# Splitting normalise-and-transpose into three interleaved steps that hold row slots between them, and adding empty steps to the routing and output pipelines

A Trainium2 kernel in raw Bass, reviewed for correctness before it was run.

## The reference

~~~python
import numpy as np
import jax
import jax.numpy as jnp
def _softmax(x, axis=-1):
    return jax.nn.softmax(x, axis=axis)
def _gelu(x):
    return jax.nn.gelu(x, approximate=True)
def _silu(x):
    return jax.nn.silu(x)
def _sigmoid(x):
    return jax.nn.sigmoid(x)
def _layernorm(x, axis=-1, eps=1e-05):
    m = jnp.mean(x, axis=axis, keepdims=True)
    v = jnp.var(x, axis=axis, keepdims=True)
    return (x - m) / jnp.sqrt(v + eps)
def _scatter_add(tgt, idx, src, axis=0):
    return tgt.at[idx].add(src)
def _segment_sum(src, seg, n):
    return jax.ops.segment_sum(src, seg, n)
kernel_name = 'mk_flamingo_gated_d2_seqx_r4_31cd4d'
def setup_inputs(seed: int=0):
    np.random.seed(seed)
    _w = jnp.asarray
    def _rec_inputs():
        import jax
        import jax.numpy as jnp
        _rk = jax.random.key(seed)
        x = 7.22e-05 + 1 * jax.random.normal(jax.random.fold_in(_rk, 1), (8, 512, 256), jnp.float32)
        _lenS = 512 - jax.random.randint(jax.random.fold_in(_rk, 7), (8,), 0, max(1, 512 // 4) + 1, jnp.int32)
        _lenS2 = 64 - jax.random.randint(jax.random.fold_in(_rk, 8), (8,), 0, max(1, 64 // 4) + 1, jnp.int32)
        _ctx_1024P = jax.random.normal(jax.random.fold_in(_rk, 11), (8, 16, 256), jnp.float32)
        _ctx_1024c = jax.random.dirichlet(jax.random.fold_in(_rk, 511), 0.3 * jnp.ones((16,), jnp.float32), (8, 64))
        _ctx_1024t = jnp.einsum('bsk,bkd->bsd', _ctx_1024c, _ctx_1024P)
        _ctx_1024t = _ctx_1024t * jax.lax.rsqrt(jnp.mean(jnp.square(_ctx_1024t)) + 1e-12) * 0.953939
        ctx_1024 = 4.13588e-05 + 0.999923 * (_ctx_1024t + 0.3 * jax.random.normal(jax.random.fold_in(_rk, 611), (8, 64, 256), jnp.float32))
        fside_BxSxS2_0 = -1.47943e-05 + 1.00017 * jax.random.normal(jax.random.fold_in(_rk, 12), (8, 512, 64), jnp.float32)
        _validS = jnp.arange(512)[None, :] < _lenS[:, None]
        _validS2 = jnp.arange(64)[None, :] < _lenS2[:, None]
        _causal = jnp.tril(jnp.ones((512, 512), dtype=bool))
        mask_BxS_ff1 = jnp.where(jnp.ones((8, 512), dtype=bool), 1.0, 0.0).astype(jnp.float32)
        mask_BxS2_ik0 = jnp.where(jnp.broadcast_to(_validS2[:, :], (8, 64)), 0, 1).astype(jnp.int32)
        _g = jax.random.normal(jax.random.fold_in(_rk, 9001), (2, 2), jnp.float32)
        _g = jnp.sign(_g) * jnp.maximum(jnp.abs(_g), 1.0) + (_g == 0) * 1.0
        g_xattn = _g[0]
        g_ffn = _g[1]
        return (x, ctx_1024, fside_BxSxS2_0, mask_BxS_ff1, mask_BxS2_ik0, g_xattn, g_ffn)
    x, ctx_1024, fside_BxSxS2_0, mask_BxS_ff1, mask_BxS2_ik0, g_xattn, g_ffn = _rec_inputs()
    def _L0_xattn_setup():
        import jax, jax.numpy as jnp
        import numpy as np
        D = 256
        key = jax.random.key(seed)
        ks = jax.random.split(key, 13)
        B, S, d = (4, 512, D)
        inp = {'q_in': jax.random.normal(ks[0], (B, S, d), jnp.float32), 'k_in': jax.random.normal(ks[1], (B, S, d), jnp.float32), 'v_in': jax.random.normal(ks[2], (B, S, d), jnp.float32), 'phi_risk': jax.random.normal(ks[3], (B, S, S), jnp.float32), 'phi_prio': jax.random.normal(ks[4], (B, S, S), jnp.float32), 'phi_impl': jax.random.normal(ks[5], (B, S, S), jnp.float32), 'Wq': jax.random.normal(ks[6], (d, d), jnp.float32) / np.sqrt(d), 'bq': jax.random.normal(ks[7], (d,), jnp.float32) * 0.01, 'Wk': jax.random.normal(ks[8], (d, d), jnp.float32) / np.sqrt(d), 'bk': jax.random.normal(ks[9], (d,), jnp.float32) * 0.01, 'Wv': jax.random.normal(ks[10], (d, d), jnp.float32) / np.sqrt(d), 'bv': jax.random.normal(ks[11], (d,), jnp.float32) * 0.01, 'beta_risk': jnp.float32(0.1), 'beta_prio': jnp.float32(0.1), 'beta_impl': jnp.float32(0.1)}
        return inp
    _L0_xattn_all = _L0_xattn_setup()
    _L0_xattn_in = {k: v for k, v in _L0_xattn_all.items() if k in ('Wq', 'bq', 'Wk', 'bk', 'Wv', 'bv', 'beta_risk', 'beta_prio', 'beta_impl')}
    del _L0_xattn_all
    def _L0_ffn_setup():
        import jax, jax.numpy as jnp
        import numpy as np
        B, S, H, I, E_ROUTED, TOP_K = (8, 512, 256, 512, 8, 2)
        def _expert(x, Wg, Wu, Wd):
            return jax.nn.silu(x @ Wg.T) * (x @ Wu.T) @ Wd.T
        key = jax.random.key(seed)
        ks = jax.random.split(key, 9)
        s = 0.02
        return {'x': jax.random.normal(ks[0], (B, S, H), dtype=jnp.float32), 'Wg_s': jax.random.normal(ks[1], (I, H), dtype=jnp.float32) * s, 'Wu_s': jax.random.normal(ks[2], (I, H), dtype=jnp.float32) * s, 'Wd_s': jax.random.normal(ks[3], (H, I), dtype=jnp.float32) * s, 'Wg': jax.random.normal(ks[4], (E_ROUTED, I, H), dtype=jnp.float32) * s, 'Wu': jax.random.normal(ks[5], (E_ROUTED, I, H), dtype=jnp.float32) * s, 'Wd': jax.random.normal(ks[6], (E_ROUTED, H, I), dtype=jnp.float32) * s, 'Wr': jax.random.normal(ks[7], (E_ROUTED, H), dtype=jnp.float32) * s, 'rb': jnp.zeros((E_ROUTED,), dtype=jnp.float32)}
    _L0_ffn_all = _L0_ffn_setup()
    _L0_ffn_in = {k: v for k, v in _L0_ffn_all.items() if k in ('Wg_s', 'Wu_s', 'Wd_s', 'Wg', 'Wu', 'Wd', 'Wr', 'rb')}
    del _L0_ffn_all
    def _L1_xattn_setup():
        import jax, jax.numpy as jnp
        import numpy as np
        B, F, T, D = (8, 64, 32, 256)
        NEG = -1e+30
        key = jax.random.key(seed)
        ks = jax.random.split(key, 10)
        s = 1.0 / np.sqrt(D)
        return {'features': jax.random.normal(ks[0], (B, F, D), jnp.float32), 'masks': jnp.ones((B, F), jnp.float32), 'textual_features': jax.random.normal(ks[1], (B, T, D), jnp.float32), 'q_masks': jax.random.randint(ks[2], (B, T), 0, 2, jnp.int32), 'Ws': jax.random.normal(ks[3], (D, D), jnp.float32) * s, 'W': jax.random.normal(ks[4], (D, D), jnp.float32) * s, 'w': jax.random.normal(ks[5], (D, 1), jnp.float32) * s, 'b': jax.random.normal(ks[6], (1, D), jnp.float32) * s, 'Wcw': jax.random.normal(ks[7], (1, D), jnp.float32) * s, 'bcw': jnp.zeros((1,), jnp.float32), 'Wcb': jax.random.normal(ks[8], (1, D), jnp.float32) * s, 'bcb': jnp.zeros((1,), jnp.float32)}
    _L1_xattn_all = _L1_xattn_setup()
    _L1_xattn_in = {k: v for k, v in _L1_xattn_all.items() if k in ('Ws', 'W', 'w', 'b', 'Wcw', 'bcw', 'Wcb', 'bcb')}
    del _L1_xattn_all
    def _L1_ffn_setup():
        import jax, jax.numpy as jnp
        import numpy as np
        B, S, D_IN, D_OUT = (16, 1024, 256, 256)
        ACT_BITS = 8
        QB = float(2 ** (ACT_BITS - 1) - 1)
        key = jax.random.key(seed)
        k1, k2, k3 = jax.random.split(key, 3)
        x = jax.random.normal(k1, (B, S, D_IN), dtype=jnp.float32)
        ternary_weight = jax.random.randint(k2, (D_OUT, D_IN), 0, 3, dtype=jnp.int32)
        bias = jax.random.normal(k3, (D_OUT,), dtype=jnp.float32)
        act_scale = (jnp.max(jnp.abs(x)) / QB).astype(jnp.float32)
        return {'x': x, 'ternary_weight': ternary_weight, 'bias': bias, 'act_scale': act_scale}
    _L1_ffn_all = _L1_ffn_setup()
    _L1_ffn_in = {k: v for k, v in _L1_ffn_all.items() if k in ('ternary_weight', 'bias', 'act_scale')}
    del _L1_ffn_all
    return {'x': x, 'ctx_1024': ctx_1024, 'fside_BxSxS2_0': fside_BxSxS2_0, 'mask_BxS_ff1': mask_BxS_ff1, 'mask_BxS2_ik0': mask_BxS2_ik0, 'g_xattn': g_xattn, 'g_ffn': g_ffn, 'L0_xattn_Wq': _L0_xattn_in['Wq'], 'L0_xattn_bq': _L0_xattn_in['bq'], 'L0_xattn_Wk': _L0_xattn_in['Wk'], 'L0_xattn_bk': _L0_xattn_in['bk'], 'L0_xattn_Wv': _L0_xattn_in['Wv'], 'L0_xattn_bv': _L0_xattn_in['bv'], 'L0_xattn_beta_risk': _L0_xattn_in['beta_risk'], 'L0_xattn_beta_prio': _L0_xattn_in['beta_prio'], 'L0_xattn_beta_impl': _L0_xattn_in['beta_impl'], 'L0_ffn_Wg_s': _L0_ffn_in['Wg_s'], 'L0_ffn_Wu_s': _L0_ffn_in['Wu_s'], 'L0_ffn_Wd_s': _L0_ffn_in['Wd_s'], 'L0_ffn_Wg': _L0_ffn_in['Wg'], 'L0_ffn_Wu': _L0_ffn_in['Wu'], 'L0_ffn_Wd': _L0_ffn_in['Wd'], 'L0_ffn_Wr': _L0_ffn_in['Wr'], 'L0_ffn_rb': _L0_ffn_in['rb'], 'L1_xattn_Ws': _L1_xattn_in['Ws'], 'L1_xattn_W': _L1_xattn_in['W'], 'L1_xattn_w': _L1_xattn_in['w'], 'L1_xattn_b': _L1_xattn_in['b'], 'L1_xattn_Wcw': _L1_xattn_in['Wcw'], 'L1_xattn_bcw': _L1_xattn_in['bcw'], 'L1_xattn_Wcb': _L1_xattn_in['Wcb'], 'L1_xattn_bcb': _L1_xattn_in['bcb'], 'L1_ffn_ternary_weight': _L1_ffn_in['ternary_weight'], 'L1_ffn_bias': _L1_ffn_in['bias'], 'L1_ffn_act_scale': _L1_ffn_in['act_scale']}
def reference(x, ctx_1024, fside_BxSxS2_0, mask_BxS_ff1, mask_BxS2_ik0, g_xattn, g_ffn, L0_xattn_Wq, L0_xattn_bq, L0_xattn_Wk, L0_xattn_bk, L0_xattn_Wv, L0_xattn_bv, L0_xattn_beta_risk, L0_xattn_beta_prio, L0_xattn_beta_impl, L0_ffn_Wg_s, L0_ffn_Wu_s, L0_ffn_Wd_s, L0_ffn_Wg, L0_ffn_Wu, L0_ffn_Wd, L0_ffn_Wr, L0_ffn_rb, L1_xattn_Ws, L1_xattn_W, L1_xattn_w, L1_xattn_b, L1_xattn_Wcw, L1_xattn_bcw, L1_xattn_Wcb, L1_xattn_bcb, L1_ffn_ternary_weight, L1_ffn_bias, L1_ffn_act_scale):
    import jax
    import jax.numpy as jnp
    def _L0_xattn_ref(q_in, k_in, v_in, phi_risk, phi_prio, phi_impl, Wq, bq, Wk, bk, Wv, bv, beta_risk, beta_prio, beta_impl):
        import jax, jax.numpy as jnp
        import numpy as np
        D = 256
        d = q_in.shape[-1]
        scale = jnp.asarray(d, q_in.dtype) ** (-0.5)
        Q = q_in @ Wq.T + bq
        K = k_in @ Wk.T + bk
        V = v_in @ Wv.T + bv
        att = jnp.einsum('bsd,btd->bst', Q, K) * scale
        att = att + beta_risk * phi_risk + beta_prio * phi_prio - beta_impl * phi_impl
        w = jax.nn.softmax(att, axis=-1)
        return jnp.einsum('bst,btd->bsd', w, V)
    def _L0_ffn_ref(x, Wg_s, Wu_s, Wd_s, Wg, Wu, Wd, Wr, rb):
        import jax, jax.numpy as jnp
        import numpy as np
        B, S, H, I, E_ROUTED, TOP_K = (8, 512, 256, 512, 8, 2)
        def _expert(x, Wg, Wu, Wd):
            return jax.nn.silu(x @ Wg.T) * (x @ Wu.T) @ Wd.T
        shared = _expert(x, Wg_s, Wu_s, Wd_s)
        logits = jnp.einsum('bsh,eh->bse', x, Wr) + rb
        probs = jax.nn.sigmoid(logits)
        scores, idx = jax.lax.top_k(probs, TOP_K)
        cw = (jax.nn.one_hot(idx, E_ROUTED, dtype=x.dtype) * scores[..., None]).sum(-2)
        out = shared
        for e in range(E_ROUTED):
            out = out + cw[..., e:e + 1] * _expert(x, Wg[e], Wu[e], Wd[e])
        return out
    def _L1_xattn_ref(features, masks, textual_features, q_masks, Ws, W, w, b, Wcw, bcw, Wcb, bcb):
        import jax, jax.numpy as jnp
        import numpy as np
        B, F, T, D = (8, 64, 32, 256)
        NEG = -1e+30
        txt_proj = jnp.einsum('btd,de->bte', textual_features, Ws)
        feat_proj = jnp.einsum('bfd,de->bfe', features, W)
        h = jnp.tanh(txt_proj[:, None, :, :] + feat_proj[:, :, None, :] + b[None, None, :, :][..., 0, :])
        rho = jnp.einsum('bftd,d->bft', h, w[:, 0])
        qm = q_masks.astype(jnp.float32)
        rho = rho + (1.0 - qm)[:, None, :] * NEG
        att = jax.nn.softmax(rho, axis=-1)
        txt_h = jnp.einsum('bft,btd->bfd', att, textual_features)
        w_s = jnp.tanh(jnp.einsum('bfd,od->bfo', txt_h, Wcw) + bcw)
        b_s = jnp.tanh(jnp.einsum('bfd,od->bfo', txt_h, Wcb) + bcb)
        return w_s * features + b_s
    def _L1_ffn_ref(x, ternary_weight, bias, act_scale):
        import jax, jax.numpy as jnp
        import numpy as np
        B, S, D_IN, D_OUT = (16, 1024, 256, 256)
        ACT_BITS = 8
        QB = float(2 ** (ACT_BITS - 1) - 1)
        scale = jnp.maximum(act_scale, 1e-05)
        x_int = jnp.clip(jnp.round(x / scale), -QB, QB)
        x_dq = jnp.nan_to_num(x_int * scale, nan=0.0, posinf=10000.0, neginf=-10000.0)
        w = ternary_weight.astype(jnp.float32) - 1.0
        return jnp.einsum('bsi,oi->bso', x_dq, w) + bias
    x = x + jnp.tanh(g_xattn[0]) * _L0_xattn_ref(_layernorm(x, axis=-1), ctx_1024, ctx_1024, fside_BxSxS2_0, fside_BxSxS2_0, fside_BxSxS2_0, L0_xattn_Wq, L0_xattn_bq, L0_xattn_Wk, L0_xattn_bk, L0_xattn_Wv, L0_xattn_bv, L0_xattn_beta_risk, L0_xattn_beta_prio, L0_xattn_beta_impl)
    x = x + jnp.tanh(g_ffn[0]) * _L0_ffn_ref(_layernorm(x, axis=-1), L0_ffn_Wg_s, L0_ffn_Wu_s, L0_ffn_Wd_s, L0_ffn_Wg, L0_ffn_Wu, L0_ffn_Wd, L0_ffn_Wr, L0_ffn_rb)
    x = x + jnp.tanh(g_xattn[1]) * _L1_xattn_ref(_layernorm(x, axis=-1), mask_BxS_ff1, ctx_1024, mask_BxS2_ik0, L1_xattn_Ws, L1_xattn_W, L1_xattn_w, L1_xattn_b, L1_xattn_Wcw, L1_xattn_bcw, L1_xattn_Wcb, L1_xattn_bcb)
    x = x + jnp.tanh(g_ffn[1]) * _L1_ffn_ref(_layernorm(x, axis=-1), L1_ffn_ternary_weight, L1_ffn_bias, L1_ffn_act_scale)
    return x
_drawn_inputs = setup_inputs
def setup_inputs(seed=0):
    import zlib
    import numpy as np
    out = dict(_drawn_inputs(seed))
    spreads = {'g_ffn': (-1.0, 0.2), 'L0_ffn_rb': (0.0, 0.7)}
    factors = {'fside_BxSxS2_0': 3.773,
     'L0_xattn_bq': 8.0,
     'L0_xattn_bk': 64.0,
     'L0_xattn_bv': 4.536,
     'L0_ffn_Wg_s': 2.756,
     'L0_ffn_Wu_s': 2.667,
     'L0_ffn_Wg': 3.221,
     'L0_ffn_Wu': 3.203,
     'L0_ffn_Wd': 3.2,
     'L0_ffn_Wr': 3.554,
     'L1_xattn_Ws': 5.735,
     'L1_xattn_W': 8.0,
     'L1_xattn_w': 3.781,
     'L1_xattn_b': 59.547}
    for name, (base, spread) in spreads.items():
        noise = np.random.default_rng([zlib.crc32(name.encode()), seed]).standard_normal(out[name].shape)
        drawn = base * np.exp(spread * noise) if base else spread * noise
        out[name] = jnp.asarray(drawn.astype(out[name].dtype))
    for name, factor in factors.items():
        out[name] = (out[name] * factor).astype(out[name].dtype)
    return out
~~~

## The kernel before

This version passed the check below.

Parts that the change does not touch are left out, as marked.

~~~python
from contextlib import ExitStack
import concourse.bass as bass
from concourse import mybir
F32 = mybir.dt.float32
BF16 = mybir.dt.bfloat16
I32 = mybir.dt.int32
U32 = mybir.dt.uint32
ALU = mybir.AluOpType
ACT = mybir.ActivationFunctionType
AX = mybir.AxisListType.X
P = 128
LN_EPS = 1e-5
NEG = -1e30
MIN_SCALE = 1e-5
QMAX = 127.0
ROUND = 1.5 * 2 ** 23
FLT_MAX = 3.4028234e38
BIAS_EVERY = 4
GROUPS = [[0], [1, 2], [3, 4], [5, 6], [7]]
class Lane:
    def __init__(self, sem):
        self.sem, self.count, self.ops, self.seen, self.last = sem, 0, [], {}, None
    def wait(self, *tokens):
        for sem, value in tokens:
            if self.seen.get(sem.name, 0) < value:
                self.seen[sem.name] = value
                self.ops.append(lambda e, s=sem, v=value: e.wait_ge(s, v))
    def do(self, instruction, *after):
        self.wait(*after)
        self.count += 1
        self.ops.append(lambda e: instruction(e).then_inc(self.sem, 1))
        self.last = (self.sem, self.count)
        return self.last
    def then(self, instruction, *after):
        return self.do(instruction, self.last, *after)
    def quiet(self, instruction):
        self.ops.append(instruction)
    def dma(self, transfer, gate, *after):
        self.wait(*after)
        gate.count += 16
        self.ops.append(lambda e: transfer(e).then_inc(gate.sem, 16))
        return (gate.sem, gate.count)
class Gate:
    def __init__(self, sem):
        self.sem, self.count = sem, 0
    def token(self):
        return (self.sem, self.count)
class Slot:
    def __init__(self, ap, gate=None, pool_gate=None):
        self.ap, self.gate, self.pool_gate, self.free, self.ready = ap, gate, pool_gate, [], None
    def take(self):
        assert self.free is not None, "taken before its last user gave it back"
        tokens, self.free = self.free, None
        return tokens
class Ring:
    def __init__(self, slots):
        self.slots, self.at = slots, -1
    def next(self):
        for _ in self.slots:
            self.at += 1
            slot = self.slots[self.at % len(self.slots)]
            if slot.free is not None:
                return slot
        assert False, "all slots are held"
def merge(*lists):
    keyed = [((i + 0.5) / len(l), n, i, s) for n, l in enumerate(lists) for i, s in enumerate(l)]
    return [s for _, _, _, s in sorted(keyed, key=lambda k: k[:3])]
def build(nc, a):
    B, S, D = a["x"].shape
    T = a["fside"].shape[2]
    E, _, I = a["WgT"].shape
    DC, IC, ST = D // P, I // P, S // P
    BT = B * T
    SCALE = float(D) ** -0.5
    EW = 2 * DC * I + IC * D
    GT = [len(g) * ST for g in GROUPS]
    RT = [2 * n + E - 1 for n in GT]
    NTM, RTM = max(GT), max(RT)
    assert sum(GROUPS, []) == list(range(B)) and D == 2 * P and T == 64 and S == 512 and I == 512
    ctx = ExitStack()
    with ctx:
        def sb(name, shape, dt=F32):
            return ctx.enter_context(nc.sbuf_tensor(name, shape, dt))
        def sem(name):
            return ctx.enter_context(nc.semaphore(name))
        def gate(name):
            return Gate(sem(name))
        expert_w = sb("expert_w", [P, E, EW])
        shared_w = sb("shared_w", [P, EW])
        stream = Ring([Slot(sb(f"x{i}", [P, ST, D]), gate(f"s_x{i}")) for i in range(6)])
        normT = Slot(sb("normT", [P, DC * S]))
        featT = [Slot(sb(f"featT{c}", [P, S])) for c in range(DC)]
        normed = Ring([Slot(sb(f"normed{i}", [P, D]), gate(f"s_normed{i}"), gate(f"s_scatter{i}")) for i in range(4)])
        wide = Ring([Slot(sb(f"wide{i}", [P, 1024])) for i in range(4)])
        attn_work, out_work = Slot(sb("attn_work", [P, 1024])), Slot(sb("out_work", [P, 1024]))
        act = Ring([Slot(sb(f"act{i}", [P, I])) for i in range(2)])
        actT = Slot(sb("actT", [P, I]))
        rows_in = Ring([Slot(sb(f"rows_in{i}", [P, D]), gate(f"s_rows_in{i}")) for i in range(2)])
        rowsT = Ring([Slot(sb(f"rowsT{i}", [P, D])) for i in range(2)])
        rows_out = Ring([Slot(sb(f"rows_out{i}", [P, D]), gate(f"s_rows_out{i}")) for i in range(2)])
        picked = Ring([Slot(sb(f"picked{i}", [P, D]), gate(f"s_picked{i}")) for i in range(3)])
# ... lines 102 to 110 left out
        maskadd = sb("maskadd", [P, BT])
        mulw = sb("mulw", [P, BT])
        addw = sb("addw", [P, BT])
        lin_bias = sb("lin_bias", [P, D])
        pick_w = sb("pick_w", [P, DC, 63])
        row_qb = sb("row_qb", [1, BT])
        row_bv = sb("row_bv", [1, D])
        row_rb = sb("row_rb", [1, E])
        ident = sb("ident", [P, P])
        identb = sb("identb", [P, P], BF16)
        before = sb("before", [P, P])
# ... lines 122 to 129 left out
        ln = {k: dict(stats=sb(f"ln_{k}_stats", [P, ST, 6]), mv=sb(f"ln_{k}_mv", [P, NTM, 2]),
                      var=sb(f"ln_{k}_var", [P, ST]), r=sb(f"ln_{k}_r", [P, NTM]),
                      t=sb(f"ln_{k}_t", [P, ST])) for k in ("att", "moe0", "moe1", "mix0", "mix1", "lin")}
        sm = {k: sb(f"sm_{k}", [P, ST]) for k in ("amax", "asum", "rmax", "rsum", "ws", "bs", "A", "B", "t")}
        prob = sb("prob", [P, NTM, E])
# ... lines 135 to 146 left out
        banks = [Slot(ctx.enter_context(nc.psum_tensor(f"bank{i}", [P, 512], F32))) for i in range(8)]
# ... lines 148 to 150 left out
        rows_dram = [nc.dram_tensor(f"rows_by_expert{g}", (RTM * P, D), F32, kind="Internal").ap() for g in range(2)]
        norm_dram = nc.dram_tensor("norm_rows", (NTM, P, D), F32, kind="Internal").ap()
        outs_dram = [nc.dram_tensor(f"expert_rows{g}", (RTM * P, D), F32, kind="Internal").ap() for g in range(2)]
        V, A, PE, G, SP = (Lane(sem(n)) for n in ("s_vector", "s_scalar", "s_tensor", "s_gpsimd", "s_sync"))
# ... lines 155 to 174 left out
        BK, TB, WW, CW, CB, BQ = (k * DC for k in range(6))
        GX, GF, BR, ASC, BCW, BCB = 0, 2, 4, 7, 8, 9
# ... lines 177 to 220 left out
        prep_ok = V.last
        def bank_for(pe=PE):
            b = misc.next()
            PE.wait(*b.take())
            return b
        def project(out, lhs, rhs, n, bias=None, row=None, parts=P):
# ... lines 227 to 249 left out
        def late_prologue():
# ... lines 251 to 255 left out
            for o in range(DC):
                project(txtT[:, o, :], lambda c, o=o: ws[:, c, o * P:(o + 1) * P], lambda c: ctxT[:, c, :], BT,
                        bias=cols[:, TB + o:TB + o + 1])
            project(mulw[:, :], lambda c: spread_w[:, c, :], lambda c: ctxT[:, c, :], BT)
            project(addw[:, :], lambda c: spread_w[:, DC + c, :], lambda c: ctxT[:, c, :], BT)
            V.do(lambda e: e.tensor_scalar(tern_w[:, :, :], tern_i, 1.0, None, ALU.subtract), late_in)
            V.do(lambda e: e.tensor_scalar(maskadd[:, :], mask_i, -1.0, 1.0, ALU.mult, ALU.add))
# ... lines 263 to 266 left out
        def load_expert(dst, WgT, WuT, WdT, *after):
            n = DC * I
            for lo, src, rows in ((0, WgT, n), (n, WuT, n), (2 * n, WdT, IC * D)):
                inner = I if src is not WdT else D
                SP.dma(lambda e, lo=lo, s=src, r=rows, i=inner: e.dma_start(
                    dst[:, lo:lo + r].rearrange("p (c n) -> p c n", n=i), chunked(s)), g_exp, *after)
        def norm_stats(k, x, ok, first=0):
            s, st = ln[k], {}
            var, r, t = s["var"][:, :], s["r"][:, first:first + ST], s["t"][:, :]
            def stats():
                for i in range(ST):
                    V.do(lambda e, i=i: e.bn_stats(s["stats"][:, i, :], x[:, i, :]))
            def aggregate():
                V.wait(V.last)
                for i in range(ST):
                    V.do(lambda e, i=i: e.bn_aggr(s["mv"][:, first + i, :], s["stats"][:, i, :]))
            def power():
                c = V.then(lambda e: e.tensor_scalar(var, s["mv"][:, first:first + ST, 1], LN_EPS, None, ALU.add))
                st["r"] = G.do(lambda e: e.tensor_tensor(r, var, halves[:, :], ALU.pow), c)
            def newton():
                V.do(lambda e: e.tensor_tensor(t, r, r, ALU.mult), st["r"])
                V.then(lambda e: e.tensor_tensor(t, t, var, ALU.mult))
                V.then(lambda e: e.tensor_scalar(t, t, -0.5, 1.5, ALU.mult, ALU.add))
                ok[0] = V.then(lambda e: e.tensor_tensor(r, r, t, ALU.mult))
            return [stats, aggregate, power, newton]
        def normalize(k, x, i, at, stats_ok):
            s, slot = ln[k], normed.next()
            slot.ready = V.do(lambda e: e.tensor_scalar(slot.ap[:, :], x[:, i, :], s["mv"][:, at, 0:1], s["r"][:, at:at + 1],
                                                        ALU.subtract, ALU.mult), stats_ok, *slot.take())
            slot.free = [slot.ready]
            return slot
        def chunks(slot):
            return slot.ap[:, :].rearrange("p (c n) -> p c n", c=DC)
        def transpose_norm(k, x, first, stats_ok, box, target, keep=None):
            def pair(h):
                def step():
                    slots = [normalize(k, x, i, first + i, stats_ok[0]) for i in (2 * h, 2 * h + 1)]
                    b = bank_for()
                    for n, slot in enumerate(slots):
                        PE.wait(slot.ready)
                        for c in range(DC):
                            f = lambda e, n=n, c=c, s=slot: e.transpose(b.ap[:, (n * DC + c) * P:(n * DC + c + 1) * P],
                                                                        s.ap[:, c * P:(c + 1) * P], ident[:, :])
                            done = PE.do(f) if c == DC - 1 else PE.quiet(f)
                        slot.free = [done] + ([keep(2 * h + n, slot)] if keep else [])
                    out = chunks(target).rearrange("p c (i n) -> p i c n", n=P)[:, 2 * h:2 * h + 2, :, :]
                    b.free = [V.do(lambda e: e.tensor_copy(out, b.ap[:, :].rearrange("p (i c n) -> p i c n", i=2, c=DC)),
                                   done, *(target.take() if h == 0 else []))]
                    box[:] = [V.last]
                return step
            return [pair(0), pair(1)]
        xs = {}
        normT_ok = {}
        kept, norm_read = {}, {}
        def attend(b):
            st = {}
            gi = next(i for i, g in enumerate(GROUPS) if b in g)
            first = GROUPS[gi].index(b) * ST
            key = f"moe{gi % 2}"
            half = (b % 2) * T
            stats1, stats2, lnT1, lnT2 = [None], [None], [], []
            def load():
                x = xs[b] = stream.next()
                x.ready = SP.dma(lambda e: e.dma_start(x.ap[:, :, :], a["x"][b].rearrange("(i p) d -> p i d", p=P)),
                                 x.gate, *x.take())
                st["side"] = SP.dma(lambda e: e.dma_start(score.ap[:, :, :], a["fside"][b].rearrange("(i p) d -> p i d", p=P)),
                                    score.gate, *score.take())
            def arrived():
                V.wait(xs[b].ready)
                V.do(lambda e: e.tensor_scalar(score.ap[:, :, :], score.ap[:, :, :], side_w, None, ALU.mult), st["side"])
            def scores():
                bk = bank_for()
                PE.wait(*lnT1, *attn_ready)
                for i in range(ST):
                    o = bk.ap[:, i * T:(i + 1) * T]
                    PE.quiet(lambda e, o=o: e.matmul(o, ones[0:1, :], row_qb[0:1, b * T:(b + 1) * T], start=True, stop=False))
                    for c in range(DC):
                        f = lambda e, o=o, c=c, i=i: e.matmul(o, attn_work.ap[:, c * S + i * P:c * S + (i + 1) * P],
                                                              keysq[:, c, b * T:(b + 1) * T], start=False, stop=c == DC - 1)
                        done = PE.do(f) if c == DC - 1 and i == ST - 1 else PE.quiet(f)
                st["scored"] = done
                sc = score.ap
                bk.free = [V.do(lambda e: e.scalar_tensor_tensor(out=sc[:, :, :], in0=bk.ap[:, 0:ST * T].rearrange("p (i t) -> p i t", t=T),
                                                                 scalar=SCALE, in1=sc[:, :, :], op0=ALU.mult, op1=ALU.add), V.last, done)]
            def softmax():
                sc, m = score.ap, sm["amax"]
                V.then(lambda e: e.tensor_reduce(m[:, :], sc[:, :, :], AX, ALU.max))
# ... lines 354 to 358 left out
            def sums():
                V.do(lambda e: e.tensor_reduce(sm["asum"][:, :], st["ex"], AX, ALU.add), st["e"])
                V.then(lambda e: e.reciprocal(sm["asum"][:, :], sm["asum"][:, :]))
                st["sum"] = V.then(lambda e: e.tensor_scalar(sm["asum"][:, :], sm["asum"][:, :], GX0, None, ALU.mult))
            def turn():
                bk, w = bank_for(), st["w"]
                PE.wait(st["e"])
                for i in range(ST):
                    f = lambda e, i=i: e.transpose(bk.ap[:, i * P:(i + 1) * P], w.ap[:, i * P:(i + 1) * P], ident[:, :])
                    done = PE.do(f) if i == ST - 1 else PE.quiet(f)
                st["eT"] = A.do(lambda e: e.activation(w.ap[:, 512:1024], bk.ap[:, :], ACT.Copy), done)
                bk.free = [st["eT"]]
            def weigh(h):
                def step():
                    bk, w, x = bank_for(), st["w"], xs[b].ap
                    PE.wait(st["eT"])
                    for n in range(2):
                        i = 2 * h + n
                        f = lambda e, i=i, n=n: e.matmul(bk.ap[:, n * D:(n + 1) * D], w.ap[half:half + T, 512 + i * P:512 + (i + 1) * P],
                                                         values[half:half + T, b // 2, :], start=True, stop=True)
                        done = PE.do(f) if n else PE.quiet(f)
                    if h == 1:
                        w.free = [done]
# ... lines 382 to 388 left out
            def attended():
                V.wait(V.last)
            def keep(i, slot):
                tok = SP.dma(lambda e: e.dma_start(norm_dram[first + i], slot.ap[:, :]), slot.gate, slot.ready,
                             *norm_read.get(first + i, []))
# ... lines 394 to 419 left out
        def route(gi):
# ... lines 421 to 423 left out
            def wide_(v):
                return v.unsqueeze(2).to_broadcast([P, n, E])
            def choose(k):
                rank = rank8[:, :].unsqueeze(1).to_broadcast([P, n, E])
                def step():
                    src, top, h = (pr, p2)[k], share[par][k][:, 0:n], hot[k][:, 0:n, :]
                    V.then(lambda e, s=src, t=top: e.tensor_reduce(t, s, AX, ALU.max))
# ... lines 431 to 434 left out
                    if k == 0:
                        V.then(lambda e, h=h: e.scalar_tensor_tensor(out=p2, in0=h, scalar=-2.0, in1=pr, op0=ALU.mult, op1=ALU.add))
                return step
            def choice():
                prob_free[:] = [V.last]
                V.then(lambda e: e.tensor_tensor(ch, hot[0][:, 0:n, :], hot[1][:, 0:n, :], ALU.add))
# ... lines 441 to 443 left out
            def count():
                bk = bank_for()
                PE.wait(V.last, consts_ok)
                W = (n + 1) * E
                PE.quiet(lambda e: e.matmul(bk.ap[:, 0:W], before[:, :], chosen[:, 0:n + 1, :].rearrange("p i e -> p (i e)"), start=True, stop=False))
                for i in range(n):
                    m = n - i
                    f = lambda e, i=i, m=m: e.matmul(bk.ap[:, (i + 1) * E:W].rearrange("p (j e) -> p j e", e=E), ones[:, :],
                                                     chosen[:, i:i + 1, :].to_broadcast([P, m, E]), start=False, stop=i == n - 1)
                    done = PE.do(f) if i == n - 1 else PE.quiet(f)
                bk.free = [V.do(lambda e: e.tensor_copy(posn[:, 0:n + 1, :].rearrange("p i e -> p (i e)"), bk.ap[:, 0:W]), done)]
            def place():
                total = posn[:, n, :]
                t2 = rt2[:, :, :]
# ... lines 458 to 464 left out
                V.then(lambda e: e.tensor_scalar(base, base, float(P), None, ALU.mult))
            def place_rows():
                pos, base = posn[:, 0:n, :], rs["base"][:, :]
                V.then(lambda e: e.tensor_tensor(pos, pos, base.unsqueeze(1).to_broadcast([P, n, E]), ALU.add))
                for k in range(2):
                    V.then(lambda e, k=k: e.tensor_tensor(rb, hot[k][:, 0:n, :], pos, ALU.mult))
                    V.then(lambda e: e.tensor_reduce(rs["pos"][:, 0:n], rb, AX, ALU.add))
                    V.then(lambda e, k=k: e.tensor_copy(slot_of[par][k][:, 0:n], rs["pos"][:, 0:n]), *gathers_done[par])
            def place_owners():
                cum = rs["cum"][:, :]
                cm = cmp_id[:, 0:R, :]
                V.then(lambda e: e.tensor_tensor(cm, cum.unsqueeze(1).to_broadcast([P, R, E]),
                                                 tile_id[:, 0:R].unsqueeze(2).to_broadcast([P, R, E]), ALU.is_le))
                V.then(lambda e: e.tensor_reduce(rs["eid"][:, 0:R], cm, AX, ALU.add))
                placed[gi] = V.then(lambda e: e.tensor_scalar(owner[par][:, 0:R], rs["eid"][:, 0:R], float(E - 1), None, ALU.min),
                                    *owner_free[par])
            rows = {}
            def reload(i):
                def step():
                    slot = rows[i] = normed.next()
                    slot.ready = SP.dma(lambda e: e.dma_start(slot.ap[:, :], norm_dram[i]), slot.gate, kept[i], *slot.take())
                    norm_read[i] = [slot.ready]
                return step
            def scatter(i):
                def step():
                    slot = rows[i]
                    for k in range(2):
                        tok = G.dma(lambda e, k=k: e.indirect_dma_start(
                            out=rows_dram[par], out_offset=bass.IndirectOffsetOnAxis(ap=slot_of[par][k][:, i:i + 1], axis=0),
                            in_=slot.ap[:, :], in_offset=None), slot.pool_gate, slot.ready, placed[gi], *rows_free[par],
                            g_zero.token())
                    slot.free = [tok, slot.ready]
                    scattered.setdefault(gi, {})[slot.pool_gate.sem.name] = tok
                return step
            moves = [s for i in range(n + 2) for s in ([scatter(i - 2)] if i > 1 else []) + ([reload(i)] if i < n else [])]
            return [choose(0), choose(1), choice, count, place, place_rows, place_owners] + moves
        placed, scattered = {}, {}
        gathers_done = [[], []]
        owner_free = [[], []]
        rows_free = [[], []]
        units = []
        work = {}
        stored = {}
        HALF = S // 2
        def shared_units(b):
            return [("shared", b, h, k) for h in range(2) for k in range(2)]
        def routed_units(gi):
            return [("routed", gi, s, None) for s in range(RT[gi])]
        def is_routed(n):
            return n < len(units) and units[n][0] == "routed"
        def fetch(n):
            if not is_routed(n) or "rows" in work.get(n, {}):
                return
            _, gi, s, _ = units[n]
            r = work.setdefault(n, {})["rows"] = rows_in.next()
            r.ready = SP.dma(lambda e: e.dma_start(r.ap[:, :], rows_dram[gi % 2][s * P:(s + 1) * P, :]), r.gate,
                             *r.take(), *scattered[gi].values())
        def turn_rows(n):
            if not is_routed(n) or "rowsT" in work.get(n, {}):
                return
            fetch(n)
            _, gi, s, _ = units[n]
            w = work[n]
            r = w["rows"]
            PE.wait(r.ready, *row_bank.take())
            for c in range(DC):
                f = lambda e, c=c: e.transpose(row_bank.ap[:, c * P:(c + 1) * P], r.ap[:, c * P:(c + 1) * P], ident[:, :])
                done = PE.do(f) if c == DC - 1 else PE.quiet(f)
            r.free = rows_free[gi % 2] = [done]
            t = w["lhsT"] = rowsT.next()
            w["rowsT"] = V.do(lambda e: e.tensor_copy(t.ap[:, :], row_bank.ap[:, 0:D]), done, *t.take())
            row_bank.free = [w["rowsT"]]
        N1 = DC * I
        def gate_products(n):
# ... lines 539 to 542 left out
            if kind == "routed":
                PE.wait(w["rowsT"], placed[gi])
                def load_owner(e):
                    w["e"] = e.value_load(owner[gi % 2][0:1, s:s + 1], min_val=0, max_val=E - 1)
                PE.quiet(load_owner)
            else:
                PE.wait(*normT_ok[gi])
# ... lines 550 to 560 left out
        def products(n, bank, lo):
            kind, _, h, k = units[n]
            w = work[n]
            PE.wait(*bank.take())
            if kind == "routed":
                t = w["lhsT"].ap
# ... lines 567 to 589 left out
        def turn_act(n):
# ... lines 591 to 593 left out
            h = w["act"]
            PE.wait(w["h"], *actT_bank.take())
            for c in range(IC):
                f = lambda e, c=c: e.transpose(actT_bank.ap[:, c * P:(c + 1) * P], h.ap[:, c * P:(c + 1) * P], ident[:, :])
# ... lines 598 to 601 left out
        def narrow(n):
            kind, gi, s, k = units[n]
            w = work.pop(n)
            if kind == "shared":
                b, h, bank = gi, s, actT_bank
                PE.wait(w["h"], *(bank.take() if k == 0 else []))
                for i in range(2):
                    for j in range(2):
# ... lines 610 to 619 left out
                return
            PE.wait(w["actT"], *row_bank.take())
            for c in range(IC):
                f = lambda e, c=c: e.matmul(row_bank.ap[:, 0:D], actT.ap[:, c * P:(c + 1) * P],
# ... lines 624 to 659 left out
        def mix_in(b):
# ... lines 661 to 664 left out
            def gather(i, k):
                def step():
                    y = picked.next()
                    y.ready = G.dma(lambda e: e.indirect_dma_start(
                        out=y.ap[:, :], out_offset=None, in_=outs_dram[par][0:RT[gi] * P, :],
                        in_offset=bass.IndirectOffsetOnAxis(ap=slot_of[par][k][:, first + i:first + i + 1], axis=0)),
                        y.gate, *stored[gi].values(), *y.take())
                    waiting.append((i, k, y))
                return step
            def add():
                i, k, y = waiting.pop(0)
                x = xs[b].ap[:, i, :]
                y.free = gathers_done[par] = [V.do(lambda e: e.scalar_tensor_tensor(
# ... lines 678 to 692 left out
        def feature(b, ec):
            def step():
                bk = bank_for()
                PE.wait(*mixT[b])
# ... lines 697 to 705 left out
        LAG = len(wide.slots) - 1
        H = S // 2
        pending = []
        def sum_unit(u):
            b, ec, m, w, ready = u
            PE.wait(ready)
            if (ec, m) == (0, 0):
                PE.wait(*rho_bank.take())
            for j in range(4):
                f = lambda e, j=j: e.matmul(rho_bank.ap[32 * j:32 * j + 32, 0:H], pick_w[:, ec, 31 - m:63 - m],
# ... lines 716 to 720 left out
        def tanh_steps(b, ec):
            def unit(m):
                def step():
                    w = wide.next()
                    free = w.take()
# ... lines 726 to 748 left out
        def mix_out(b):
            st = {}
            stats4, x = [None], _Later(xs, b)
            def scores():
                w = st["w"] = out_work
                st["ev"] = V.do(lambda e: e.tensor_copy(w.ap[:, 0:H], rho_bank.ap[:, 0:H]), rho_done[b], *w.take())
                rho_bank.free = [st["ev"]]
            def turn():
                w, bk = st["w"], bank_for()
                PE.wait(st["ev"])
# ... lines 759 to 767 left out
                bk.free = [V.last]
            def softmax():
                V.then(lambda e: e.tensor_reduce(sm["rmax"][:, :], rho[:, :, :], AX, ALU.max))
                V.then(lambda e: e.tensor_tensor(rho[:, :, :], rho[:, :, :], sm["rmax"][:, :].unsqueeze(2).to_broadcast([P, ST, T]),
                                                 ALU.subtract))
                st["e"] = A.do(lambda e: e.activation(rho_e[:, :, :], rho[:, :, :], ACT.Exp), V.last)
            def weigh():
                V.do(lambda e: e.tensor_reduce(sm["rsum"][:, :], rho_e[:, :, :], AX, ALU.add), st["e"])
                V.then(lambda e: e.reciprocal(sm["rsum"][:, :], sm["rsum"][:, :]))
            def weigh_with(out, vec):
                def step():
                    cv = vec[:, b * T:(b + 1) * T].unsqueeze(1).to_broadcast([P, ST, T])
                    V.then(lambda e: e.tensor_tensor(rho[:, :, :], rho_e[:, :, :], cv, ALU.mult))
                    V.then(lambda e: e.tensor_reduce(sm[out][:, :], rho[:, :, :], AX, ALU.add))
                    V.then(lambda e: e.tensor_tensor(sm[out][:, :], sm[out][:, :], sm["rsum"][:, :], ALU.mult))
                return step
            def squash():
                A.do(lambda e: e.activation(sm["ws"][:, :], sm["ws"][:, :], ACT.Tanh, bias=scal[:, BCW:BCW + 1]), V.last)
                st["wb"] = A.do(lambda e: e.activation(sm["bs"][:, :], sm["bs"][:, :], ACT.Tanh, bias=scal[:, BCB:BCB + 1]))
            def apply():
                own = ln[f"mix{b % 2}"]
                r, mean, Ac, Bc = own["r"][:, 0:ST], own["mv"][:, 0:ST, 0], sm["A"][:, :], sm["B"][:, :]
                V.do(lambda e: e.tensor_tensor(Ac, sm["ws"][:, :], r, ALU.mult), st["wb"])
                V.then(lambda e: e.tensor_scalar(Ac, Ac, GX1, None, ALU.mult))
                V.then(lambda e: e.tensor_tensor(sm["t"][:, :], Ac, mean, ALU.mult))
                V.then(lambda e: e.scalar_tensor_tensor(out=Bc, in0=sm["bs"][:, :], scalar=GX1, in1=sm["t"][:, :],
                                                        op0=ALU.mult, op1=ALU.subtract))
                V.then(lambda e: e.tensor_scalar(Ac, Ac, 1.0, None, ALU.add))
            def apply_to_x():
                V.wait(V.last)
                for i in range(ST):
                    V.do(lambda e, i=i: e.tensor_scalar(x.ap[:, i, :], x.ap[:, i, :], sm["A"][:, i:i + 1], sm["B"][:, i:i + 1],
                                                        ALU.mult, ALU.add))
                V.wait(V.last)
            def quantize(i):
                def step():
                    s, o = normalize("lin", x.ap, i, i, stats4[0]), normed.next()
                    q = out_work.ap[:, S:2 * S].bitcast(BF16)[:, i * D:(i + 1) * D]
                    V.then(lambda e: e.tensor_scalar(o.ap[:, :], s.ap[:, :], inv_step, 0.0, ALU.mult, ALU.max), *o.take())
                    V.do(lambda e: e.tensor_scalar(s.ap[:, :], s.ap[:, :], inv_step, 0.0, ALU.mult, ALU.min))
                    V.then(lambda e: e.tensor_tensor(s.ap[:, :], s.ap[:, :], o.ap[:, :], ALU.add))
                    V.then(lambda e: e.tensor_scalar(s.ap[:, :], s.ap[:, :], QMAX, -QMAX, ALU.min, ALU.max))
                    V.then(lambda e: e.tensor_scalar(q, s.ap[:, :], ROUND, ROUND, ALU.add, ALU.subtract), *(out_work.take() if i == 0 else []))
                    s.free = o.free = [V.last]
                return step
            def turn_quant():
                w, bk = out_work, bank_for()
                pb, q = bk.ap[:, :].bitcast(BF16), w.ap[:, S:2 * S].bitcast(BF16)
                PE.wait(V.last)
                for n in range(ST * DC):
                    f = lambda e, n=n: e.transpose(pb[:, n * P:(n + 1) * P], q[:, n * P:(n + 1) * P], identb[:, :])
                    done = PE.do(f) if n == ST * DC - 1 else PE.quiet(f)
                st["qT"] = V.do(lambda e: e.tensor_copy(w.ap[:, 0:S].bitcast(BF16), pb), done)
                bk.free = [st["qT"]]
            def linear(h):
                def step():
                    w, bk = out_work, bank_for()
                    qT = w.ap[:, 0:S].bitcast(BF16)
                    PE.wait(st["qT"])
                    for n in range(2):
                        i = 2 * h + n
                        for c in range(DC):
                            f = lambda e, i=i, n=n, c=c: e.matmul(bk.ap[:, n * D:(n + 1) * D], qT[:, (i * DC + c) * P:(i * DC + c + 1) * P],
                                                                  tern_w[:, c, :], start=c == 0, stop=c == DC - 1)
                            done = PE.do(f) if n and c == DC - 1 else PE.quiet(f)
                    if h == 1:
                        w.free = [done]
                    for n in range(2):
                        xi = x.ap[:, 2 * h + n, :]
                        V.do(lambda e, xi=xi: e.tensor_tensor(xi, xi, lin_bias[:, :], ALU.add))
                        V.then(lambda e, xi=xi, n=n: e.scalar_tensor_tensor(out=xi, in0=bk.ap[:, n * D:(n + 1) * D], scalar=gated_step,
                                                                            in1=xi, op0=ALU.mult, op1=ALU.add), done)
                    bk.free = [V.last]
                    if h == 1:
                        slot = xs[b]
                        slot.free = [SP.dma(lambda e: e.dma_start(a["out"][b].rearrange("(i p) d -> p i d", p=P), slot.ap[:, :, :]),
                                            slot.gate, V.last)]
                return step
            return ([scores, turn, softmax, weigh, weigh_with("ws", mulw), weigh_with("bs", addw), squash, apply, apply_to_x]
                    + norm_stats("lin", x, stats4)) + [quantize(i) for i in range(ST)] + [turn_quant, linear(0), linear(1)]
        unfinished = []
        def mix(gi):
            g = GROUPS[gi]
            steps = mix_in(g[0]) + [feature(g[0], 0), feature(g[0], 1)]
            for n, b in enumerate(g):
                out = unfinished[:]
                steps += out[:1] + merge(tanh_steps(b, 0), out[1:])
                a1 = tanh_steps(b, 1)
                flush = a1.pop()
                more = []
                if n + 1 < len(g):
                    a1 = merge(a1, mix_in(g[n + 1]) + [feature(g[n + 1], 0)])
                    more = [feature(g[n + 1], 1)]
                steps += a1 + [flush] + more
                unfinished[:] = mix_out(b)
            return steps
        late_prologue()
        temps_read = [PE.last, V.last]
        experts_in = [None]
        def load_weights():
            load_expert(shared_w[:, :], a["WgsT"], a["WusT"], a["WdsT"])
            zero_rows(rows_dram[0])
            for k in range(E):
                load_expert(expert_w[:, k, :], a["WgT"][k], a["WuT"][k], a["WdT"][k], *(temps_read if k >= E - 2 else []))
            zero_rows(rows_dram[1])
            experts_in[0] = g_exp.token()
        def run(steps):
            for s in steps:
                s()
        NG = len(GROUPS)
        ahead = attend(0)
        run(ahead[:1])
        load_weights()
        run(ahead[1:])
        misc.slots, misc.at = [banks[7]], 0
        for b in GROUPS[0][1:]:
            run(merge(expert_steps(shared_units(b - 1)), attend(b)))
        run(merge(expert_steps(shared_units(GROUPS[0][-1])), route(0)))
        for gi in range(NG):
# ... lines 887 to 890 left out
            for k in range(parts):
# ... lines 892 to 904 left out
                run(merge(*[l for l in (pipe[4:], other, beside) if l]))
        misc.slots, misc.at = [banks[i] for i in (7, 0, 1, 2, 3, 4, 5)], -1
        on_scalar_too[0] = False
        run(mix(NG - 1) + unfinished)
        SP.wait(*[t for x in stream.slots for t in x.free])
        block = ctx.enter_context(nc.Block())
        for name, lane in (("sync", SP), ("gpsimd", G), ("scalar", A), ("vector", V), ("tensor", PE)):
# ... lines 912 to 924 left out
def kernel(**inputs):
# ... lines 926 to 929 left out
    B, T = i["ctx_1024"].shape[0], i["ctx_1024"].shape[1]
    D = i["x"].shape[2]
# ... lines 932 to 951 left out
    for name, v in arrays.items():
        v = np.ascontiguousarray(v)
        feed[f"in_{name}"] = v
        args[name] = nc.dram_tensor(f"in_{name}", v.shape, mybir.dt.from_np(v.dtype), kind="ExternalInput").ap()
    args["out"] = nc.dram_tensor("out", i["x"].shape, F32, kind="ExternalOutput").ap()
# ... lines 957 to 960 left out
~~~

## The change

The tensor engine should not arrive at a transpose or count while the vector engine is still producing its operand. `transpose_norm` now normalises two row tiles in one step and transposes them in the next, keeping the two `normed` slots marked as held in between. `pause` steps before `count`, `turn` and `turn_quant` leave room in the merged order for other lists' work, so that producers finish before their consumers reach the head of the queue. The arithmetic is unchanged; only the emission order moves.

~~~diff
--- before.py
+++ after.py
@@ -64,8 +64,10 @@
         assert False, "all slots are held"
 def merge(*lists):
     keyed = [((i + 0.5) / len(l), n, i, s) for n, l in enumerate(lists) for i, s in enumerate(l)]
     return [s for _, _, _, s in sorted(keyed, key=lambda k: k[:3])]
+def pause():
+    pass
 def build(nc, a):
     B, S, D = a["x"].shape
     T = a["fside"].shape[2]
     E, _, I = a["WgT"].shape
@@ -297,25 +299,32 @@
             return slot
         def chunks(slot):
             return slot.ap[:, :].rearrange("p (c n) -> p c n", c=DC)
         def transpose_norm(k, x, first, stats_ok, box, target, keep=None):
-            def pair(h):
-                def step():
-                    slots = [normalize(k, x, i, first + i, stats_ok[0]) for i in (2 * h, 2 * h + 1)]
-                    b = bank_for()
-                    for n, slot in enumerate(slots):
-                        PE.wait(slot.ready)
-                        for c in range(DC):
-                            f = lambda e, n=n, c=c, s=slot: e.transpose(b.ap[:, (n * DC + c) * P:(n * DC + c + 1) * P],
-                                                                        s.ap[:, c * P:(c + 1) * P], ident[:, :])
-                            done = PE.do(f) if c == DC - 1 else PE.quiet(f)
-                        slot.free = [done] + ([keep(2 * h + n, slot)] if keep else [])
-                    out = chunks(target).rearrange("p c (i n) -> p i c n", n=P)[:, 2 * h:2 * h + 2, :, :]
-                    b.free = [V.do(lambda e: e.tensor_copy(out, b.ap[:, :].rearrange("p (i c n) -> p i c n", i=2, c=DC)),
-                                   done, *(target.take() if h == 0 else []))]
-                    box[:] = [V.last]
-                return step
-            return [pair(0), pair(1)]
+            slots = []
+            def scale(h):
+                for i in (2 * h, 2 * h + 1):
+                    slot = normalize(k, x, i, first + i, stats_ok[0])
+                    slot.free = None
+                    slots.append(slot)
+            def turn(h):
+                b = bank_for()
+                for n in range(2):
+                    slot = slots.pop(0)
+                    PE.wait(slot.ready)
+                    for c in range(DC):
+                        f = lambda e, n=n, c=c, s=slot: e.transpose(b.ap[:, (n * DC + c) * P:(n * DC + c + 1) * P],
+                                                                    s.ap[:, c * P:(c + 1) * P], ident[:, :])
+                        done = PE.do(f) if c == DC - 1 else PE.quiet(f)
+                    slot.free = [done] + ([keep(2 * h + n, slot)] if keep else [])
+                out = chunks(target).rearrange("p c (i n) -> p i c n", n=P)[:, 2 * h:2 * h + 2, :, :]
+                b.free = [V.do(lambda e: e.tensor_copy(out, b.ap[:, :].rearrange("p (i c n) -> p i c n", i=2, c=DC)),
+                               done, *(target.take() if h == 0 else []))]
+                box[:] = [V.last]
+            def both():
+                turn(0)
+                scale(1)
+            return [lambda: scale(0), both, lambda: turn(1)]
         xs = {}
         normT_ok = {}
         kept, norm_read = {}, {}
         def attend(b):
@@ -496,9 +505,9 @@
                     slot.free = [tok, slot.ready]
                     scattered.setdefault(gi, {})[slot.pool_gate.sem.name] = tok
                 return step
             moves = [s for i in range(n + 2) for s in ([scatter(i - 2)] if i > 1 else []) + ([reload(i)] if i < n else [])]
-            return [choose(0), choose(1), choice, count, place, place_rows, place_owners] + moves
+            return [choose(0), choose(1), choice, pause, count, place, place_rows, place_owners] + moves
         placed, scattered = {}, {}
         gathers_done = [[], []]
         owner_free = [[], []]
         rows_free = [[], []]
@@ -842,10 +851,10 @@
                         slot = xs[b]
                         slot.free = [SP.dma(lambda e: e.dma_start(a["out"][b].rearrange("(i p) d -> p i d", p=P), slot.ap[:, :, :]),
                                             slot.gate, V.last)]
                 return step
-            return ([scores, turn, softmax, weigh, weigh_with("ws", mulw), weigh_with("bs", addw), squash, apply, apply_to_x]
-                    + norm_stats("lin", x, stats4)) + [quantize(i) for i in range(ST)] + [turn_quant, linear(0), linear(1)]
+            return ([scores, pause, turn, softmax, weigh, weigh_with("ws", mulw), weigh_with("bs", addw), squash, apply, apply_to_x]
+                    + norm_stats("lin", x, stats4)) + [quantize(i) for i in range(ST)] + [pause, pause, turn_quant, linear(0), linear(1)]
         unfinished = []
         def mix(gi):
             g = GROUPS[gi]
             steps = mix_in(g[0]) + [feature(g[0], 0), feature(g[0], 1)]
~~~

## The check

The check is the build for the chip, then a run in the instruction-level simulator with its race detector on. The run must end, and the outputs must be finite and agree with the reference within bounds. The ways it can end:

A. it passes
B. a data race: two accesses to the same memory (SBUF, PSUM or DRAM) that nothing orders, a PSUM bank conflict among them
C. a semaphore race: a wait that different increments can meet, or an increment or clear that is not ordered with a wait and can change what the wait sees
D. deadlock or hang: instructions wait on each other for ever, whether the build finds the cycle, the simulator stops, or the run times out
E. NaN or inf turns up in an output or on the way
F. wrong values: finite, but they differ from the reference by more than the check allows
G. a read of memory that was never written or still holds another tile's data, or an access out of bounds
H. the build refuses the kernel: no space, an operand or instruction that the hardware rules do not allow, or a check of the builder such as low-precision accumulation
I. the chip stops the program with an error

## The review, before the run

Every wait names a token of an instruction already emitted, and each lane replays in emission order. Reordering steps therefore cannot create a wait cycle. What it can break is a build assertion on slots, or data whose lifetime rests only on emission order.

**`normed` ring, four slots (main suspicion).**
- `scale(h)` takes two slots, and `slot.free = None` keeps them out of `Ring.next()` until `turn(h)` gives them back.
- `both` runs `turn(0)` before `scale(1)`, so one `transpose_norm` never holds more than two.
- `route` moves run reload 0, reload 1, scatter 0, reload 2, and so on, so route also holds at most two.
- The visible merge has three lists: `pipe[4:], other, beside`. They appear to be expert work, attend or route, and mix. Two holders of two make exactly four.
- Each allocation still fits. `scale` starts from zero held with at most two held elsewhere. `reload(i)` for i ≥ 2 follows `scatter(i-2)`, so at most 1+2 are held.

**`quantize` with few free slots.** `normalize` leaves `s.free` non-None, so `normed.next()` could return `s` again if the other three slots were held. That would give wrong values. Inside `mix`, `mix_out` is merged with `tanh_steps(b, 0)` and `mix_in` with `tanh_steps(b, 1)`, so they never overlap. The other list holds at most two, so `s` and `o` are distinct.

**Ordering of the held slots.**
- V writes after `*slot.take()`, PE waits on `slot.ready`, and `keep` on SP waits on `slot.ready`.
- `slot.free = [done] + keep` covers both readers.
- Each reuse of `slot.gate` follows a wait on its previous DMA, directly or through V and PE, so no two DMAs are in flight on one gate.

**Closures.** `b`, `out` and `done` are locals of each `turn(h)` call, and `n`, `c`, `s` are default arguments. Deferred lambdas see the right bank and slot. `slots` belongs to one `transpose_norm` call and is first in, first out.

**Data read later than before.** `scale(1)` reads `x`, `mv` and `r` before any later step of the same list changes them. `box` is final after `turn(1)`, and its readers come later in the list.

**Targets.** `target.take()` moved into `turn(0)`, which sits later in its list. `normT` and `attn_work` therefore have more time to be given back. PSUM banks are still taken and freed inside one step.

**Pauses.** `count` and `turn_quant` wait on the current `V.last`, which can only be a later count. `turn` waits on `st["ev"]`. `out[:1]` is still `scores`, and `a1.pop()` is still the flush. Neither the attend head `ahead[:1]` nor `pipe[4:]` changes.

**Routing tables shared by parity.** `choose` overwrites `share[par]` with no token that names the mix `add` that reads it: its `V.then` waits for whatever V instruction was emitted last, so it covers the add only if emission order puts the add first. By estimate, the second batch's last add stays near 52% of the mix list. Route in a two-part group starts near 76%. A one-tile-set group such as `[7]` overwrites only columns 0 to 3. The shift is under one percent.

**Least trusted: the `stream` ring, six slots.**
- With batches 1 to 5 held, loading batch 6 needs batch 0's `linear(1)` to have been emitted.
- `mix_out` grew by three steps and `mix_in` by one. That release moves about four steps later, in a list about eight steps longer.
- `load` itself moves slightly earlier.
- If the old margin was too thin, `all slots are held` fires at build. The lines that divide the work into parts are not shown.

**Numerics, shapes, dtypes.** Identical instructions and access patterns.

Chances: A 81%, B 2%, C 1%, D 2%, E 1%, F 4%, G 1%, H 8%, I 0%.

Forecast: A

## The result

The version passed the check.

## Which parts matter

Each of these was run through the same check:

- the change without its part at lines 301 to 317 (from `def pair(h):`) of the kernel before: passed the check
- the change without its part at lines 500 to 500 (from `return [choose(0), choose(1), choice, count, place, place_rows, place_`) of the kernel before: passed the check

## Why

The change adds no compute or DMA instruction and alters no operand, apart from which ring slot or bank a step draws. It changes when instructions are emitted and how long two `normed` slots are held, so the risks are slot lifetime, data that rests on emission order, and build assertions.

**Slots held between two steps.** `scale(h)` calls `normalize`, which leaves `slot.free = [slot.ready]`, and then sets `slot.free = None`. `Ring.next()` skips any slot whose `free` is `None`, so no other list can take the slot before `turn(h)`.
- Without that line, another list could wrap the four-slot ring between the two steps and write the slot again. It would also replace `slot.ready`, so the transpose would wait for the new tenant and read its rows. That slip was not run.
- `turn` returns the slot with `slot.free = [done] + ([keep(2 * h + n, slot)] if keep else [])`, so the next writer waits for the transpose and for the store to `norm_dram`.

**How many slots are held.** `both` runs `turn(0)` before `scale(1)`, so one `transpose_norm` holds at most two of the four slots. In `route`, `scatter(i-2)` precedes `reload(i)`, which also gives at most two. Exchanging the two calls in `both` would raise the first figure to four, and any other holder could then trip `all slots are held`. That was not run.

**`quantize` on the same ring.** It takes `s` through `normalize` without marking it held, then calls `normed.next()` for `o`. The two differ as long as one more slot is free. Two slots held elsewhere still leave two. Three held elsewhere would give the same slot twice.

**Transposes and banks.** `V.do` takes the slot's tokens before writing, and `PE.wait(slot.ready)` precedes each pair of transposes. A PSUM bank is taken by `bank_for()` and given back through `b.free` inside the same `turn`, so `transpose_norm` holds no bank across steps. The deferred lambdas bind `n`, `c` and `s` as defaults and see the `b` and `out` of their own call.

**Pauses.** `pause` emits nothing. After it, `count` and `turn_quant` wait on whatever `V.last` has become, which is the same token or a later one on a lane with a single rising count. `turn` in `mix_out` waits on `st["ev"]`, which a pause cannot alter. `out_work` stays taken from `quantize(0)` until `linear(1)`, so steps let in by the two pauses before `turn_quant` cannot take it.

**What the runs show.** The whole change passed. It also passed without the rewritten `transpose_norm`, and without the pause in `route`. Neither part is therefore needed for the other to pass the check. The pauses in `mix_out` were not removed alone; that was not run.

**What stays open.** Longer lists shift steps in the merged order. The six-slot `stream` ring did not run out and the parity tables such as `share[par]` caused no error that the check could see, but no run shows how much margin either has. Nor does any run show whether the tensor engine now waits less.

## On a chip

The pass says nothing about time: the purpose is to keep the tensor engine from waiting on the vector engine, and the Trainium skill's page "TensorE: Matmul & The Clock Gate" ties its clock to sustained activity, so only a profile would show a gain. Two engines meeting in one bank and quadrant is an error on the chip by the page "PSUM — Partial Sum Buffer"; in `transpose_norm` the code keeps the engines apart through `bank_for()` and `b.free`.

## The review in hindsight

The review was right. The deciding step was the slot count: "`both` runs `turn(0)` before `scale(1)`, so one `transpose_norm` never holds more than two", joined with `slot.free = None` and with the order of `reload` and `scatter`. It also tied the pauses to waits that can only become later, which settles, without any timing argument, that `count` and `turn_quant` still wait for their producers; data that rests on emission order alone is a separate question.

The place it trusted least, the `stream` ring, did not assert. The estimates there and for `share[par]` were positions in merged lists; the pass agrees with them but does not confirm the figures.

One point was left unsaid. The line about DMAs in flight covers `slot.gate` only, while `scatter` starts two on one `pool_gate`. That is safe because the kept `tok` is the second one's total, which needs the full increments of both, and the change does not touch it.

## What to carry to other kernels

When one step is split into a producer step and a consumer step, check that the buffer is marked as held across the gap and that the give-back names every reader. Then add up the slots that all merged lists can hold at once against the ring's size, including any place that takes two slots in one step. Empty steps do not weaken a wait on a lane's latest rising count, but they can shift the other steps of the merged lists, so look for data protected only by emission order and for rings that assert when they run out.
